# A change to a kernel

A Trainium2 kernel in raw Bass. Each change is traced through the code before it is run; then its result is given, and at the end why.

## The inputs

From the reference program:

~~~python
kernel_name = 'mk_decoder_preln_d1_seqx_r8_06d996'
~~~

The reference program's inputs, by name, type and shape:

~~~text
x: float32 [4, 256, 256]
ctx_1024: float32 [4, 256, 128]
L0_attn_Wq: float32 [256, 256]
L0_attn_Wk: float32 [256, 256]
L0_attn_Wv: float32 [256, 256]
L0_attn_Wo: float32 [256, 256]
L0_xattn_Wq: float32 [128, 128]
L0_xattn_bq: float32 [128]
L0_xattn_Wk: float32 [128, 128]
L0_xattn_bk: float32 [128]
L0_ffn_router_w: float32 [256, 64]
L0_ffn_router_bias: float32 [64]
L0_ffn_wg: float32 [64, 256, 64]
L0_ffn_wu: float32 [64, 256, 64]
L0_ffn_wd: float32 [64, 64, 256]
L0_ffn_swg: float32 [2, 256, 256]
L0_ffn_swu: float32 [2, 256, 256]
L0_ffn_swd: float32 [2, 256, 256]
~~~

## The kernel

This version passes the check below. Parts that the changes do not touch are left out, as marked.

~~~python
from contextlib import ExitStack
import concourse.bass as bass
from concourse import mybir
P = 128
ALU = mybir.AluOpType
ACT = mybir.ActivationFunctionType
F32 = mybir.dt.float32
BF16 = mybir.dt.bfloat16
I32 = mybir.dt.int32
U32 = mybir.dt.uint32
AX = mybir.AxisListType
HEADS = 16
EPS = 1e-5
MASKED = -1e30
TOP = 4
PARTS = 6
MISC_BANKS = 4
GROUP = 8
Y_SLOTS = 4
PT_SLOTS = 8
ROW_SLOTS = 4
SKIPPED = 8192
def stage_order(batches):
    order = [("ln1_stats", 0), ("ln1_apply", 0), ("x_weights",)]
    last = batches - 1
    for k in range(batches + 2):
        if k <= last:
            order += [("x_turn", k), ("qk", k, 0), ("qk", k, 1), ("v", k)]
            if k < last:
                order += [("ln1_stats", k + 1), ("ln1_apply", k + 1)]
        if 1 <= k <= last + 1:
            order += [("m_turn", k - 1), ("ctx_turn", k - 1), ("ctx_qk", k - 1)]
        if k <= last:
            order += [("stack", k, t, x, half) for t in range(2) for x in range(2) for half in range(2)]
        fill = {}
        if k >= 2:
            fill = {0: [("o_back", k - 2, 0), ("o_back", k - 2, 1)], 2: [("o_turn", k - 2)], 4: [("wo", k - 2), ("ln2_stats", k - 2)],
                    6: [("ln2_apply", k - 2), ("ln2_turn", k - 2)], 8: [("xattn", k - 2), ("ln3_stats", k - 2)],
                    10: [("ln3_apply", k - 2), ("ln3_turn", k - 2)], 12: [("router", k - 2)], 14: [("choose", k - 2)]}
        if 1 <= k <= last + 1:
            fill.setdefault(1, []).append(("energy", k - 1))
            fill.setdefault(7, []).append(("att_turn", k - 1))
        if k == last + 2:
            fill[1] = [("sh_up", 0)]
            fill[3] = [("sh_up", 1)]
            fill[5] = [("sh_up", 2)]
            fill[7] = [("sh_up", 3)]
            fill[9] = [("sh_down", 0), ("sh_down", 1)]
            fill[11] = [("sh_down", 2)]
            fill[13] = [("sh_down", 3)]
        for h in range(HEADS):
            if k <= last:
                order.append(("scores", k, h))
            if 1 <= k <= last + 1:
                order.append(("probs", k - 1, h))
                if h % 2 == 1:
                    order.append(("causal", k - 1, h // 2))
                if h % 4 == 1 and h > 4:
                    order.append(("pv", k - 1, h // 4 - 1))
            order += fill.get(h, [])
        if k <= last:
            order.append(("m_parts", k))
        if 1 <= k <= last + 1:
            order.append(("pv", k - 1, HEADS // 4 - 1))
    order += [("rank",), ("sh_up", 4), ("starts",), ("sh_up", 5), ("tiles",), ("positions",)]
    order += [("sh_up", 6), ("sh_up", 7)] + [("sh_down", T) for T in range(4, 8)]
    return order
IN_MISC = ("x_weights", "x_turn", "qk", "v", "m_turn", "ctx_turn", "ctx_qk", "stack", "energy", "att_turn",
           "o_back", "o_turn", "wo", "ln2_turn", "xattn", "ln3_turn", "router", "pv", "sh_down", "rank", "starts", "tiles")
def decoder_layer(nc, x, ctx, wq, wk, wv, wo, xwq, xbq, xwk, xbk, rw, rb, wg, wu, wd, swg, swu, swd, out):
    B, S, D = x.shape
    C = ctx.shape[2]
    E, _, F = wg.shape
    SH, _, HS = swg.shape
    DK = D // HEADS
    N = B * S
    NT = N // P
    TB = S // P
    DC = D // P
    HC = SH * HS // P
    PAIRS = N * TOP
    MAX_TILES = -(-(PAIRS // P + E) // GROUP) * GROUP
    MIN_LAST = (PAIRS // P - 1) // GROUP
    MAX_LAST = MAX_TILES // GROUP - 1
    ROW = D + 2
    SCALE = float(DK) ** -0.5
    assert TB == 2 and DC == 2 and C == P and HEADS * DK == D and F * 2 == P and D == 2 * P and HC == 4
    ORDER = stage_order(B)
    MISC = {s: i for i, s in enumerate([s for s in ORDER if s[0] in IN_MISC])}
    with ExitStack() as stack:
        def sb(name, shape, dt=F32):
            return stack.enter_context(nc.sbuf_tensor("sb_" + name, shape, dt))
        def sem(name):
            return stack.enter_context(nc.semaphore(name))
        def bank(name):
            return stack.enter_context(nc.psum_tensor("ps_" + name, [P, 512], F32))
# ... lines 97 to 99 left out
        rows_dram = nc.dram_tensor("rows_scratch", (PAIRS + P, ROW), F32, kind="Internal").ap()
        y_dram = nc.dram_tensor("y_scratch", (PAIRS, D), F32, kind="Internal").ap()
        shared_region = sb("attention_or_down", [P, E * D])
        at = [0]
        def part(words):
            at[0] += words
            return shared_region[:, at[0] - words:at[0]]
        stacks = [part(2 * HEADS * S // 2).bitcast(BF16).rearrange("p (x h t) -> p x h t", x=2, h=HEADS) for _ in range(2)]
        pt = part(PT_SLOTS * 3 * P).rearrange("p (s c) -> p s c", s=PT_SLOTS)
        stk = [part(HEADS * PARTS * DK).bitcast(BF16).rearrange("p (x h r d) -> p x h r d", x=2, h=HEADS, r=PARTS)
               for _ in range(2)]
        v_ones = [part(TB * HEADS * 32).rearrange("p (t h j) -> p t h j", t=TB, h=HEADS) for _ in range(2)]
# ... lines 112 to 120 left out
        flat = sb("flat", [P, NT, D])
# ... lines 122 to 124 left out
        row_out = rows_or_at[:, :].rearrange("p (s r) -> p s r", s=ROW_SLOTS)
# ... lines 126 to 135 left out
        ctx_qk = early[:, 1536:2048].rearrange("p (x t) -> p x t", x=2)
# ... lines 137 to 146 left out
        ident = sb("ident", [P, P])
        ident_b = sb("ident_b", [P, P], BF16)
        mask_b = sb("mask_b", [P, 2, P], BF16)
        before_b = sb("before_b", [P, P], BF16)
        ones_b = sb("ones_b", [P, P], BF16)
        ones = sb("ones", [P, P])
        before = sb("before", [E, E])
        upto = sb("upto", [E, E])
        iota_e = sb("iota_e", [P, E])
        iota_t = sb("iota_t", [P, MAX_TILES])
        iota_p = sb("iota_p", [P, 1])
        neg_half = sb("neg_half", [P, 2])
        pair_info = sb("pair_info", [P, NT * TOP, 2])
# ... lines 160 to 220 left out
        rows_filled = sem("rows_filled")
        row_sent = [sem(f"row_sent{i}") for i in range(ROW_SLOTS)]
# ... lines 223 to 228 left out
        def misc_take(eng, s):
            i = MISC[s]
            if i >= MISC_BANKS:
                eng.wait_ge(misc_free[i % MISC_BANKS], i // MISC_BANKS)
            return misc[i % MISC_BANKS]
        def misc_wait(eng, s):
            i = MISC[s]
            eng.wait_ge(misc_full[i % MISC_BANKS], i // MISC_BANKS + 1)
            return misc[i % MISC_BANKS]
        def full(s):
            return misc_full[MISC[s] % MISC_BANKS]
        def free(s):
            return misc_free[MISC[s] % MISC_BANKS]
        def as_bf16(b):
            return b[:, :].bitcast(BF16)
        def key_blocks(blocks, h):
            v = blocks.rearrange("p (a c) -> p a c", a=3)
            return (v[:, 1::-1, :], v[:, 2, :]) if h % 2 == 0 else (v[:, 1:3, :], v[:, 0, :])
        block = stack.enter_context(nc.Block())
        NG = HEADS // 4
        @block.sync
        def _(sp):
# ... lines 251 to 258 left out
            sp.dma_start(x_bias[:, 1:2], xbk.rearrange("(p o) -> p o", o=1)).then_inc(xb_in, 16)
            sp.dma_start(w_o[:, :, :], wo.rearrange("(c p) n -> p c n", p=P)).then_inc(wo_in, 16)
            sp.dma_start(r_w[:, :, :], rw.rearrange("(c p) n -> p c n", p=P)).then_inc(r_in, 16)
            sp.dma_start(r_bias[:, :], rb.rearrange("(o e) -> o e", o=1).broadcast_to([P, E])).then_inc(r_in, 16)
# ... lines 263 to 267 left out
            def load_experts(n):
                nonlocal loads
                for e0, i, w in late[loads:loads + n]:
                    sp.dma_start(gate_up[:, e0:e0 + 8, i, :], w[e0:e0 + 8].rearrange("e (p c) f -> p e (c f)", p=P)).then_inc(gu_in, 16)
                loads += n
# ... lines 273 to 283 left out
            sp.wait_ge(ln1_ok, 2 * B)
            sp.dma_start(rows_dram[PAIRS:PAIRS + P, :], flat[:, :, :].rearrange("p t d -> p (t d)")[:, 0:ROW]).then_inc(tail_in, 16)
            for e0 in range(0, E, 16):
                sp.dma_start(down_w[:, e0:e0 + 16, :], wd[e0:e0 + 16].rearrange("e f n -> f e n")).then_inc(dw_in, 16)
            for i in range(ROW_SLOTS):
                sp.wait_ge(row_sent[i], 16 * NT * TOP // ROW_SLOTS)
            sp.wait_ge(tail_in, 16)
            sp.wait_ge(tiles_ok, 1)
            sp.wait_ge(down_done, NT)
            last = nc.sync.value_load(tile_i[0:1, 2 * MAX_TILES:2 * MAX_TILES + 1], min_val=MIN_LAST, max_val=MAX_LAST)
            groups = last + 1
            def load_rows(j, i):
                first = nc.sync.value_load(tile_i[0:1, bass.ds(i + MAX_TILES, 1)], min_val=0, max_val=PAIRS)
                if not isinstance(i, int):
                    sp.wait_ge(turned, i - GROUP + 1)
                    sp.wait_ge(pair_here, i - GROUP + 1)
                sp.dma_start(row_in[:, j, :], rows_dram[bass.ds(first, P), :]).then_inc(row_here[j], 16)
# ... lines 301 to 305 left out
            for j in range(Y_SLOTS):
                sp.wait_ge(y_sent[j], groups * (16 * GROUP // Y_SLOTS))
            for T in range(NT):
                sp.dma_start(y_back[:, T, :, :], y_dram[T * P * TOP:(T + 1) * P * TOP, :].rearrange("(p k) n -> p k n", k=TOP)) \
                    .then_inc(y_loaded[T], 16)
            for T in range(NT):
                sp.wait_ge(sum_ok, T + 1)
                b, t = divmod(T, TB)
                sp.dma_start(out[b, t * P:(t + 1) * P, :], xres[:, T, :]).then_inc(stored, 16)
            sp.wait_ge(stored, 16 * NT)
        @block.tensor
        def _(pe):
            def turn(dst, src, idm, s, last):
                ins = pe.transpose(dst, src, idm)
                if last:
                    ins.then_inc(full(s), 1)
            def turn_feat(s, src):
                b = misc_take(pe, s)
                for c in range(DC):
                    for t in range(TB):
                        turn(b[:, (c * TB + t) * P:(c * TB + t + 1) * P], src[:, t, c * P:(c + 1) * P], ident[:, :], s,
                             c == DC - 1 and t == TB - 1)
            pe.wait_ge(consts, 1)
            for s in ORDER:
                stage, a = s[0], s[1:]
                if stage == "x_weights":
                    pe.wait_ge(xw_in, 32)
                    b = misc_take(pe, s)
                    for i in range(2):
                        turn(b[:, i * P:(i + 1) * P], x_w[:, i, :], ident[:, :], s, i == 1)
                elif stage == "x_turn":
                    pe.wait_ge(ln1_ok, a[0] + 1)
                    turn_feat(s, flat[:, a[0] * TB:(a[0] + 1) * TB, :])
                elif stage == "qk":
                    k, t = a
                    if k == 0 and t == 0:
# ... lines 342 to 347 left out
                elif stage == "v":
                    b = misc_take(pe, s)
                    for t in range(TB):
                        for c in range(DC):
                            ins = pe.matmul(b[:, t * D:(t + 1) * D], x_t[:, c, t * P:(t + 1) * P], w_qkv[:, c, 2 * D:3 * D],
                                            start=c == 0, stop=c == DC - 1)
                    ins.then_inc(full(s), 1)
                elif stage == "stack":
                    k, t, xx, half = a
                    pe.wait_ge(stk_ok, 2 * k + t + 1)
                    pe.wait_ge(stk3_ok, 2 * k + t + 1)
                    b = as_bf16(misc_take(pe, s))
                    for i in range(8):
                        ins = pe.transpose(b[0:PARTS * DK, i * P:(i + 1) * P],
                                           stk[t][:, xx, half * 8 + i, :, :].rearrange("p r d -> p (r d)"), ident_b[:, :])
                    ins.then_inc(full(s), 1)
                elif stage == "scores":
                    k, h = a
                    n = k * HEADS + h
# ... lines 367 to 369 left out
                    if n >= 2:
                        pe.wait_ge(scores_used, n - 1)
                    sq, b = stacks[k % 2], score_banks[n % 2]
                    R = PARTS * DK
                    pe.matmul(b[:, 0:2 * P], sq[0:R, 0, h, P:2 * P], sq[0:R, 1, h, :], start=True, stop=False, skip_group_check=True)
                    pe.matmul(b[:, 2 * P:3 * P], sq[0:R, 0, h, 0:P], sq[0:R, 1, h, 0:P], start=False, stop=False, skip_group_check=True)
                    pe.matmul(b[:, P:3 * P], ident_b[:, :], mask_b[:, :, :].rearrange("p a b -> p (a b)"),
                              start=False, stop=True, skip_group_check=True).then_inc(scores_full, 1)
                elif stage == "m_turn":
                    k, = a
                    pe.wait_ge(m_part_ok, k + 1)
                    b = as_bf16(misc_take(pe, s))
                    for t in range(TB):
                        turn(b[0:3 * HEADS, t * P:(t + 1) * P], m_part[:, t, :, :].rearrange("p r h -> p (r h)"), ident_b[:, :], s, t == 1)
                elif stage == "probs":
                    k, h = a
# ... lines 386 to 391 left out
                    R = PARTS * DK + 3
# ... lines 393 to 472 left out
                elif stage == "router":
# ... lines 474 to 478 left out
                    for t in range(TB):
                        T = k * TB + t
# ... lines 481 to 500 left out
                elif stage == "sh_down":
                    T, = a
# ... lines 503 to 518 left out
                elif stage == "starts":
# ... lines 520 to 525 left out
                    pe.matmul(b[0:E, 1:2], before[:, :], cnt[:, 0:1], start=True, stop=True)
                    pe.matmul(b[:, 64:64 + E], wide[:, 0, :], before[:, :], start=True, stop=True).then_inc(full(s), 1)
                elif stage == "tiles":
                    pe.wait_ge(span_ok, 2)
                    b = misc_take(pe, s)
                    M = MAX_TILES
                    pe.matmul(b[:, 0:M], ones[0:E, :], in_tile[:, 0, :], start=True, stop=True)
                    pe.matmul(b[:, M:2 * M], wide[:, 1, :], in_tile[:, 1, :], start=True, stop=True)
                    pe.matmul(b[:, 2 * M:3 * M], wide[:, 2, :], in_tile[:, 1, :], start=True, stop=True)
                    pe.matmul(b[:, 3 * M:3 * M + 1], ones[0:E, :], cnt[:, 1:2], start=True, stop=True).then_inc(full(s), 1)
            pe.wait_ge(tiles_ok, 1)
            for i in range(MISC_BANKS):
# ... lines 538 to 545 left out
            def read_expert(j, i):
                nc.tensor.reg_load(expert[j], tile_i[0:1, bass.ds(i, 1)])
            def expert_of(j):
                return nc.tensor.snap(expert[j], min_val=0, max_val=E - 1)
            def turn_rows(q, j, i):
                pe.wait_ge(row_here[j], q * 16 + 16)
                rows = row_in[:, j, 0:D].rearrange("p (m c) -> p c m", c=DC)
                pe.transpose(xt_b[j % 2][:, 0:P], rows[:, 0, :], ident[:, :])
                pe.transpose(xt_b[j % 2][:, P:2 * P], rows[:, 1, :], ident[:, :]).then_inc(turned, 1)
            def gate_and_up(j, i):
                e = expert_of(j)
                pe.wait_ge(xt_here, i + 1)
                b = gu_b[j % 2]
                for c in range(DC):
                    ins = pe.matmul(b[:, 0:2 * F], xt_in[:, j % 2, c, :], gate_up[:, bass.ds(e, 1), :, c * F:(c + 1) * F],
                                    start=c == 0, stop=c == DC - 1)
                ins.then_inc(gu_done, 1)
            def turn_h(j, i):
                here = i + 1 if isinstance(i, int) else nc.tensor.to_reg(i + 1)
                pe.wait_ge(tiles_ok, 1)
                pe.wait_ge(h_here, here)
                pe.transpose(ht_b[j % 2][0:F, 0:P], h_in[:, j % 2, :], ident[:, :]).then_inc(h_turned, 1)
            def down(j, i):
                e = expert_of(j)
                pe.wait_ge(ht_here, i + 1)
                if not isinstance(i, int) or i >= 2:
                    pe.wait_ge(y_here, i - 1)
                pe.matmul(y_b[j % 2][:, 0:D], ht_in[:, j % 2, :], down_w[:, bass.ds(e, 1), :], start=True, stop=True).then_inc(y_done, 1)
# ... lines 574 to 598 left out
        def _(eng):
            A = nc.scalar
            def load_context(b_):
                eng.dma_start(ctx_sb, ctx[b_].rearrange("(t p) c -> p t c", p=P)).then_inc(ctx_in, 16)
            load_context(0)
            for s in ORDER:
                stage, a = s[0], s[1:]
                if stage == "x_weights":
                    b = misc_wait(eng, s)
                    A.copy(x_wt[:, :, :], b[:, 0:2 * C].rearrange("p (x c) -> p x c", x=2)).then_inc(xwt_ok, 1)
                    eng.wait_ge(xwt_ok, 1)
                    eng.sem_inc(free(s), 1)
                elif stage == "x_turn":
                    k, = a
                    b = misc_wait(eng, s)
                    if k >= 1:
                        misc_wait(eng, ("v", k - 1))
                    A.copy(x_t, b[:, :].rearrange("p (c t) -> p c t", c=DC)).then_inc(xt_ok, 1)
                    eng.wait_ge(xt_ok, k + 1)
                    eng.sem_inc(free(s), 1)
                elif stage == "qk":
# ... lines 620 to 622 left out
                    if n >= 1:
                        eng.wait_ge(stk_ok, n)
                    A.copy(part1, b[:, :]).then_inc(part1_ok, 1)
                elif stage == "v":
                    k, = a
# ... lines 628 to 630 left out
                    if k == 0:
                        eng.wait_ge(consts, 1)
                    A.copy(v_ones[k % 2][:, :, :, 0:DK], b[:, :].rearrange("p (t h d) -> p t h d", t=TB, h=HEADS)).then_inc(v_ok, 1)
                    eng.wait_ge(v_ok, k + 1)
                    eng.sem_inc(free(s), 1)
                elif stage == "stack":
                    k, t, xx, half = a
                    if half == 1:
# ... lines 639 to 641 left out
                        A.copy(stacks[k % 2][0:PARTS * DK, xx, 8:16, t * P:(t + 1) * P],
                               b[0:PARTS * DK, :].rearrange("p (h t) -> p h t", h=8)).then_inc(stack_ok_a, 1)
                        eng.wait_ge(stack_ok_a, 4 * k + 2 * t + xx + 1)
                        eng.sem_inc(free(s), 1)
                elif stage == "m_turn":
                    k, = a
                    b = as_bf16(misc_wait(eng, s))
                    if k >= 1:
                        eng.wait_ge(m_rows, 48 * k)
                    A.copy(m_t[:, :], b[0:3 * HEADS, 0:S]).then_inc(mt_ok, 1)
                    eng.wait_ge(mt_ok, k + 1)
                    eng.sem_inc(free(s), 1)
                    for r in range(3):
                        eng.dma_start(stacks[k % 2][96 + r:97 + r, 0, :, :], m_t[HEADS * r:HEADS * (r + 1), :]).then_inc(m_rows, 16)
                elif stage == "probs":
                    k, h = a
# ... lines 658 to 662 left out
                elif stage == "pv":
# ... lines 664 to 666 left out
                    if g == 0 and k >= 1:
                        misc_wait(eng, ("o_back", k - 1, 1))
                    A.copy(o_t[:, g, :], b[:, 0:S]).then_inc(ot_ok, 1)
                    eng.wait_ge(ot_ok, NG * k + g + 1)
                    eng.sem_inc(free(s), 1)
                elif stage in ("o_turn", "ln2_turn"):
# ... lines 673 to 675 left out
                    if n >= 2:
                        misc_wait(eng, ("wo", k) if stage == "ln2_turn" else ("xattn", k - 1))
                    A.copy(feat[:, :, :], b[:, :].rearrange("p (c t) -> p c t", c=DC)).then_inc(feat_ok, 1)
                    eng.wait_ge(feat_ok, n)
                    eng.sem_inc(free(s), 1)
                elif stage == "ctx_turn":
                    k, = a
                    b = misc_wait(eng, s)
                    if k >= 1:
                        misc_wait(eng, ("ctx_qk", k - 1))
                    A.copy(ctx_t, b[:, 0:S]).then_inc(ctxt_ok, 1)
                    eng.wait_ge(ctxt_ok, k + 1)
                    eng.sem_inc(free(s), 1)
                    if k + 1 < B:
                        load_context(k + 1)
                elif stage == "ctx_qk":
                    k, = a
                    if k == 0:
                        eng.wait_ge(xb_in, 32)
                    b = misc_wait(eng, s)
                    if k >= 1:
                        misc_wait(eng, ("energy", k - 1))
                    A.activation(ctx_qk[:, 0, :], b[:, 0:S], ACT.Identity, bias=x_bias[:, 0:1])
                    A.activation(ctx_qk[:, 1, :], b[:, S:2 * S], ACT.Identity, bias=x_bias[:, 1:2]).then_inc(ctxqk_ok, 1)
                    eng.wait_ge(ctxqk_ok, k + 1)
                    eng.sem_inc(free(s), 1)
                elif stage == "energy":
                    k, = a
                    eng.wait_ge(emax_ok, k + 1)
                    b = misc_wait(eng, s)
                    if k >= 1:
                        misc_wait(eng, ("att_turn", k - 1))
                    for t in range(TB):
                        ins = A.activation(att[:, t, :], b[:, t * S:(t + 1) * S], ACT.Exp, bias=e_max[:, 2 + t:3 + t],
                                           accum_out=e_sum[:, t:t + 1])
                    ins.then_inc(esum_ok, 1)
                    eng.wait_ge(esum_ok, k + 1)
                    eng.sem_inc(free(s), 1)
                elif stage == "att_turn":
                    k, = a
                    b = misc_wait(eng, s)
                    if k >= 2:
                        misc_wait(eng, ("xattn", k - 2))
                    A.copy(att_t[:, k % 2, :, :], b[:, :].rearrange("p (c m) -> p c m", c=DC)).then_inc(attt_ok, 1)
                    eng.wait_ge(attt_ok, k + 1)
                    eng.sem_inc(free(s), 1)
                elif stage == "ln3_turn":
                    k, = a
                    b = misc_wait(eng, s)
                    A.copy(flat_t[:, :, k * S:(k + 1) * S], b[:, :].rearrange("p (c t) -> p c t", c=DC)).then_inc(flatt_ok, 1)
                    eng.wait_ge(flatt_ok, k + 1)
                    eng.sem_inc(free(s), 1)
                elif stage == "router":
                    k, = a
                    eng.wait_ge(logits_ok, k + 1)
# ... lines 731 to 733 left out
                        ins = A.activation(expd[:, t, :], logits[:, t, :], ACT.Exp, bias=r_max[:, t:t + 1], accum_out=r_sum[:, t:t + 1])
                    ins.then_inc(expd_ok, 1)
                elif stage == "sh_up":
                    i, = a
                    eng.wait_ge(up_full, i + 1)
                    if i >= 2:
                        eng.wait_ge(hid_ok, i - 1)
                    b = (score_banks, prob_banks)[i % 2][0]
                    A.activation(sil[:, i % 2, :], b[:, :], ACT.Silu).then_inc(sil_ok, 1)
            eng.wait_ge(info_ok, B)
            misc_wait(eng, ("xattn", B - 1))
            for n in range(NT * TOP):
                T, slot = n // TOP, n % ROW_SLOTS
                if n >= ROW_SLOTS:
                    eng.wait_ge(row_sent[slot], 16 * (n // ROW_SLOTS))
                A.copy(row_out[:, slot, 0:D], flat[:, T, :])
                A.copy(row_out[:, slot, D:ROW], pair_info[:, n, :]).then_inc(rows_filled, 1)
            eng.wait_ge(tiles_ok, 1)
            last = nc.scalar.value_load(tile_i[0:1, 2 * MAX_TILES:2 * MAX_TILES + 1], min_val=MIN_LAST, max_val=MAX_LAST)
            groups = last + 1
            gu_b, y_b = prob_banks, misc[2:4]
            SENT = 16 * GROUP // Y_SLOTS
            def silu(j, i):
                eng.wait_ge(gu_done, i + 1)
                if not isinstance(i, int) or i >= 2:
                    eng.wait_ge(h_here, i - 1)
                A.activation(sil_in[:, j % 2, :], gu_b[j % 2][:, 0:F], ACT.Silu).then_inc(sil_here, 1)
            def weigh(q, j, i):
                eng.wait_ge(y_done, i + 1)
                if not isinstance(i, int) or i >= Y_SLOTS:
                    eng.wait_ge(y_sent[j % Y_SLOTS], q * SENT + j // Y_SLOTS * 16)
                A.activation(y_out[:, j % Y_SLOTS, :], y_b[j % 2][:, 0:D], ACT.Copy, scale=pair_w[:, j:j + 1]).then_inc(y_here, 1)
# ... lines 766 to 782 left out
        def _(eng):
            V = nc.vector
            steps = [0]
            def then(ins):
                steps[0] += 1
                ins.then_inc(dve, 1)
                eng.wait_ge(dve, steps[0])
            def stats(k, b_):
                for t in range(TB):
                    ins = V.bn_stats(bn[:, t, :], xres[:, b_ * TB + t, :])
                then(ins)
                for t in range(TB):
                    ins = V.bn_aggr(mv[:, t, :], bn[:, t, :])
                then(ins)
                V.tensor_scalar(mv[:, :, 1], mv[:, :, 1], EPS, None, ALU.add).then_inc(var_ok, 1)
            norm = [0]
            def apply(b_, dst, done):
                norm[0] += 1
                eng.wait_ge(rstd_ok, norm[0])
                for t in range(TB):
                    ins = V.tensor_scalar(dst[:, t, :], xres[:, b_ * TB + t, :], mv[:, t, 0:1], rstd[:, t:t + 1],
                                          ALU.subtract, ALU.mult)
                ins.then_inc(done, 1)
            res = [0]
            for s in ORDER:
                stage, a = s[0], s[1:]
                if stage in ("ln1_stats", "ln2_stats", "ln3_stats"):
                    k, = a
                    if stage == "ln1_stats":
                        eng.wait_ge(x_in[k], 16)
                    stats(stage, k)
                elif stage == "ln1_apply":
                    k, = a
                    apply(k, flat[:, k * TB:(k + 1) * TB, :], ln1_ok)
                elif stage == "ln2_apply":
                    apply(a[0], tok, tok_ok)
                elif stage == "ln3_apply":
                    k, = a
                    apply(k, flat[:, k * TB:(k + 1) * TB, :], ln1_ok)
                elif stage == "qk":
                    k, t = a
                    n = 2 * k + t
                    eng.wait_ge(part1_ok, n + 1)
                    b = misc_wait(eng, s)
                    if n >= 1:
                        eng.wait_ge(stk3_ok, n)
                    V.tensor_tensor(rest, b[:, :], part1, ALU.subtract).then_inc(rest_ok, 1)
                    eng.wait_ge(rest_ok, n + 1)
                    eng.sem_inc(free(s), 1)
                    V.tensor_copy(part2, rest).then_inc(part2_ok, 1)
                    if k >= 1:
                        misc_wait(eng, ("stack", k - 1, t, 1, 1))
                    p1 = part1.rearrange("p (x h d) -> p x h d", x=2, h=HEADS)
                    p2 = part2.rearrange("p (x h d) -> p x h d", x=2, h=HEADS)
                    q_, k_ = stk[t][:, 0], stk[t][:, 1]
                    for r in range(3):
                        V.tensor_copy(q_[:, :, r, :], p1[:, 0])
                    for r in (0, 3, 5):
                        V.tensor_copy(k_[:, :, r, :], p1[:, 1])
                    eng.wait_ge(part2_ok, n + 1)
                    for r in (3, 4):
                        V.tensor_copy(q_[:, :, r, :], p2[:, 0])
                    for r in (1, 4):
                        ins = V.tensor_copy(k_[:, :, r, :], p2[:, 1])
                    ins.then_inc(stk_ok, 1)
                elif stage == "stack":
                    k, t, xx, half = a
                    if half == 0:
                        b = as_bf16(misc_wait(eng, s))
                        if k >= 2:
                            eng.wait_ge(probs_full, HEADS * (k - 1))
                        V.tensor_copy(stacks[k % 2][0:PARTS * DK, xx, 0:8, t * P:(t + 1) * P],
                                      b[0:PARTS * DK, :].rearrange("p (h t) -> p h t", h=8)).then_inc(stack_ok_d, 1)
                        eng.wait_ge(stack_ok_d, 4 * k + 2 * t + xx + 1)
                        eng.sem_inc(free(s), 1)
                elif stage == "scores":
                    k, h = a
# ... lines 860 to 863 left out
                elif stage == "m_parts":
                    k, = a
                    eng.wait_ge(scores_used, HEADS * (k + 1))
                    if k >= 1:
                        misc_wait(eng, ("m_turn", k - 1))
                    V.tensor_scalar(m_neg[:, 0, :], m_raw[:, :, 2], -1.0, None, ALU.mult)
                    then(V.tensor_tensor(m_neg[:, 1, :], m_raw[:, :, 0], m_raw[:, :, 1], ALU.max))
# ... lines 871 to 873 left out
                    then(V.tensor_copy(m_part[:, :, 1, :], m_rest[:, :, :]))
                    V.tensor_tensor(m_part[:, :, 2, :], m_rest[:, :, :], m_part[:, :, 1, :], ALU.subtract).then_inc(m_part_ok, 1)
                elif stage == "o_back":
                    k, t = a
                    b = misc_wait(eng, s)
                    heads = b[:, :].rearrange("p (h j) -> p h j", j=32)
                    if t == 0 and k >= 1:
                        misc_wait(eng, ("ln2_turn", k - 1))
                    then(V.reciprocal(o_rec[:, :], heads[:, :, DK]))
                    ins = V.tensor_tensor(tok[:, t, :].rearrange("p (h d) -> p h d", h=HEADS), heads[:, :, 0:DK],
# ... lines 884 to 923 left out
                elif stage == "choose":
# ... lines 925 to 934 left out
                    eng.wait_ge(expd_ok, k + 1)
                    misc_wait(eng, ("ln2_turn", k))
                    for t in range(TB):
                        ins = V.tensor_tensor(prod[:, t], chosen[:, T0 + t, :, :], expd[:, t, :].unsqueeze(1).to_broadcast([P, TOP, E]), ALU.mult)
# ... lines 939 to 948 left out
                elif stage == "sh_up":
# ... lines 950 to 952 left out
                    if i == HC:
                        misc_wait(eng, ("sh_down", 3))
                    b = (score_banks, prob_banks)[i % 2][1]
                    V.tensor_tensor(hid[:, j, :], b[:, :], sil[:, i % 2, :], ALU.mult).then_inc(hid_ok, 1)
                elif stage == "sh_down":
                    T, = a
# ... lines 959 to 991 left out
                elif stage == "tiles":
                    M = MAX_TILES
# ... lines 994 to 1016 left out
            def take_rows(q, j, i):
                eng.wait_ge(row_here[j], q * 16 + 16)
                if not isinstance(i, int):
                    eng.wait_ge(y_sent[j % Y_SLOTS], q * (16 * GROUP // Y_SLOTS) + 16 * (j // Y_SLOTS - 1))
                V.tensor_copy(pair_w[:, j:j + 1], row_in[:, j, D + 1:D + 2])
                V.tensor_tensor(pair_i[:, j:j + 1], row_in[:, j, D:D + 1], penalty[:, bass.ds(i, 1)], ALU.add).then_inc(pair_here, 1)
            def keep_turned(j, i):
                eng.wait_ge(turned, i + 1)
                V.tensor_copy(xt_in[:, j % 2, :, :], xt_b[j % 2][:, 0:2 * P].rearrange("p (c t) -> p c t", c=DC)).then_inc(xt_here, 1)
            def hidden(j, i):
                eng.wait_ge(sil_here, i + 1)
                V.tensor_tensor(h_in[:, j % 2, :], gu_b[j % 2][:, F:2 * F], sil_in[:, j % 2, :], ALU.mult).then_inc(h_here, 1)
            def keep_h(j, i):
                eng.wait_ge(h_turned, i + 1)
                if not isinstance(i, int) or i >= 2:
                    eng.wait_ge(y_done, i - 1)
                V.tensor_copy(ht_in[:, j % 2, :], ht_b[j % 2][0:F, 0:P]).then_inc(ht_here, 1)
# ... lines 1034 to 1050 left out
            keep_h(-1, end - 1)
            for T in range(NT):
                eng.wait_ge(y_loaded[T], 16)
                then(V.tensor_tensor(y_back[:, T, 0:2, :], y_back[:, T, 0:2, :], y_back[:, T, 2:4, :], ALU.add))
                then(V.tensor_tensor(y_back[:, T, 0, :], y_back[:, T, 0, :], y_back[:, T, 1, :], ALU.add))
                V.tensor_tensor(xres[:, T, :], xres[:, T, :], y_back[:, T, 0, :], ALU.add).then_inc(sum_ok, 1)
        @block.gpsimd
        def _(eng):
            G = nc.gpsimd
            steps = [0]
            def then(ins):
                steps[0] += 1
                ins.then_inc(pool, 1)
                eng.wait_ge(pool, steps[0])
            G.memset(ident[:, :], 0.0)
            G.memset(mask_b[:, :, :], 0.0)
            G.memset(ones[:, :], 1.0)
            G.memset(ones_b[:, :], 1.0)
            G.memset(neg_half[:, :], -0.5)
            for v in v_ones:
                then(G.memset(v[:, :, :, DK:32], 1.0))
            for st in stacks:
                then(G.memset(st[96:99, 1, :, :], 1.0))
            then(G.memset(iota_p[:, :], 0.0))
            G.affine_select(out=ident[:, :], in_=ident[:, :], pattern=[[-1, P]], compare_op=ALU.not_equal, fill=1.0, base=0, channel_multiplier=1)
            G.affine_select(out=mask_b[:, :, :], in_=mask_b[:, :, :], pattern=[[0, 2], [-1, P]], compare_op=ALU.is_ge, fill=MASKED, base=0,
                            channel_multiplier=1)
            then(G.affine_select(out=before_b[:, :], in_=ones_b[:, :], pattern=[[1, P]], compare_op=ALU.is_gt, fill=0.0, base=0,
                                 channel_multiplier=-1))
            G.affine_select(out=before[:, :], in_=ones[0:E, 0:E], pattern=[[1, E]], compare_op=ALU.is_gt, fill=0.0, base=0, channel_multiplier=-1)
            then(G.affine_select(out=upto[:, :], in_=ones[0:E, 0:E], pattern=[[1, E]], compare_op=ALU.is_ge, fill=0.0, base=0,
                                 channel_multiplier=-1))
            then(G.tensor_copy(ident_b[:, :], ident[:, :]))
            eng.sem_inc(consts, 1)
            def iotas():
                G.iota(iota_e[:, :], pattern=[[1, E]], base=0, channel_multiplier=0, allow_small_or_imprecise_dtypes=True)
                G.iota(iota_t[:, :], pattern=[[1, MAX_TILES]], base=0, channel_multiplier=0, allow_small_or_imprecise_dtypes=True)
                G.iota(iota_p[:, :], pattern=[[0, 1]], base=0, channel_multiplier=1, allow_small_or_imprecise_dtypes=True)
                then(G.iota(pair_info[:, :, 0].rearrange("p (t k) -> p t k", t=NT), pattern=[[P * TOP, NT], [1, TOP]], base=0,
                            channel_multiplier=TOP, allow_small_or_imprecise_dtypes=True))
                eng.sem_inc(iota_ok, 1)
            norm = 0
            for s in ORDER:
                stage, a = s[0], s[1:]
                if stage in ("ln1_stats", "ln2_stats", "ln3_stats"):
                    norm += 1
                    eng.wait_ge(var_ok, norm)
                    G.tensor_tensor(rstd[:, :], mv[:, :, 1], neg_half[:, :], ALU.pow).then_inc(rstd_ok, 1)
                    if norm == 1:
                        iotas()
                elif stage == "qk":
                    k, t = a
                    n = 2 * k + t
                    eng.wait_ge(part2_ok, n + 1)
                    if k >= 1:
                        misc_wait(eng, ("stack", k - 1, t, 1, 1))
                    r_ = rest.rearrange("p (x h d) -> p x h d", x=2, h=HEADS)
                    p2 = part2.rearrange("p (x h d) -> p x h d", x=2, h=HEADS)
                    G.tensor_tensor(stk[t][:, 0, :, 5, :], r_[:, 0], p2[:, 0], ALU.subtract)
                    G.tensor_tensor(stk[t][:, 1, :, 2, :], r_[:, 1], p2[:, 1], ALU.subtract).then_inc(stk3_ok, 1)
                elif stage == "causal":
                    k, i = a
                    eng.wait_ge(probs_used, k * HEADS + 2 * i + 2)
                    lo = (2 * i) % PT_SLOTS
                    v = pt[:, lo:lo + 2, :].rearrange("p s c -> p (s c)")[:, P:5 * P].rearrange("p (a c) -> p a c", a=4)
                    G.affine_select(out=v, in_=v, pattern=[[0, 4], [1, P]], compare_op=ALU.is_ge, fill=0.0, base=0,
                                    channel_multiplier=-1).then_inc(causal_ok, 1)
            eng.wait_ge(pos_ok, 1)
            for n in range(NT * TOP):
                slot = n % ROW_SLOTS
                eng.wait_ge(rows_filled, n + 1)
                G.indirect_dma_start(rows_dram, bass.IndirectOffsetOnAxis(pos_i[:, n:n + 1], 0), row_out[:, slot, :], None) \
                    .then_inc(row_sent[slot], 16)
            last = nc.gpsimd.value_load(tile_i[0:1, 2 * MAX_TILES:2 * MAX_TILES + 1], min_val=MIN_LAST, max_val=MAX_LAST)
            groups = last + 1
            bound = nc.gpsimd.to_reg(PAIRS - 1)
            def send(j, i):
                here = i + 1 if isinstance(i, int) else nc.gpsimd.to_reg(i + 1)
                eng.wait_ge(pos_ok, 1)
                eng.wait_ge(y_here, here)
                G.indirect_dma_start(y_dram, bass.IndirectOffsetOnAxis(pair_i[:, j:j + 1], 0), y_out[:, j % Y_SLOTS, :], None,
                                     bounds_check=bound, oob_is_err=False).then_inc(y_sent[j % Y_SLOTS], 16)
# ... lines 1133 to 1137 left out
_INS = ['x', 'ctx_1024', 'L0_attn_Wq', 'L0_attn_Wk', 'L0_attn_Wv', 'L0_attn_Wo', 'L0_xattn_Wq', 'L0_xattn_bq', 'L0_xattn_Wk',
        'L0_xattn_bk', 'L0_ffn_router_w', 'L0_ffn_router_bias', 'L0_ffn_wg', 'L0_ffn_wu', 'L0_ffn_wd', 'L0_ffn_swg', 'L0_ffn_swu',
        'L0_ffn_swd']
def kernel(**inputs):
# ... lines 1142 to 1146 left out
    for name in _INS:
        a = np.ascontiguousarray(inputs[name])
        arrays[f"in_{name}"] = a
        args.append(nc.dram_tensor(f"in_{name}", a.shape, mybir.dt.from_np(a.dtype), kind="ExternalInput").ap())
    args.append(nc.dram_tensor("out_0", arrays["in_x"].shape, F32, kind="ExternalOutput").ap())
# ... lines 1152 to 1155 left out
~~~

## The check

Each version is built for the chip and then run in the instruction-level simulator with its race detector on. The run must end, and the outputs must be finite and agree with the reference within bounds. A version can fail by a data race, a semaphore race, a deadlock, NaN or inf, wrong values, a read of memory that it has not written, or a refusal by the build. The simulator fills memory that was never written with NaN and refuses most reads of bytes that still belong to an earlier tile.

## Change 1, to the kernel above

~~~diff
--- before.py
+++ after.py
@@ -11,59 +11,73 @@
 AX = mybir.AxisListType
 HEADS = 16
 EPS = 1e-5
+TOP = 4
 MASKED = -1e30
-TOP = 4
 PARTS = 6
 MISC_BANKS = 4
 GROUP = 8
 Y_SLOTS = 4
 PT_SLOTS = 8
-ROW_SLOTS = 4
+ROW_SLOTS = TOP
 SKIPPED = 8192
 def stage_order(batches):
-    order = [("ln1_stats", 0), ("ln1_apply", 0), ("x_weights",)]
     last = batches - 1
-    for k in range(batches + 2):
-        if k <= last:
-            order += [("x_turn", k), ("qk", k, 0), ("qk", k, 1), ("v", k)]
-            if k < last:
-                order += [("ln1_stats", k + 1), ("ln1_apply", k + 1)]
-        if 1 <= k <= last + 1:
-            order += [("m_turn", k - 1), ("ctx_turn", k - 1), ("ctx_qk", k - 1)]
+    order = [("ln1_stats", 0), ("ln1_apply", 0), ("x_turn", 0), ("qk", 0, 0), ("stack_parts", 0, 0), ("qk", 0, 1), ("stack_parts", 0, 1),
+             ("x_weights",)]
+    for k in range(batches + 1):
+        if k >= 1:
+            order.append(("m_turn", k - 1))
         if k <= last:
             order += [("stack", k, t, x, half) for t in range(2) for x in range(2) for half in range(2)]
-        fill = {}
+            order.append(("v", k))
+        fill = {h: [] for h in range(HEADS)}
+        if k < last:
+            fill[0] += [("ln1_stats", k + 1)]
+            fill[1] += [("ln1_apply", k + 1)]
+            fill[3] += [("x_turn", k + 1)]
+            fill[5] += [("qk", k + 1, 0)]
+            fill[7] += [("stack_parts", k + 1, 0)]
+            fill[9] += [("qk", k + 1, 1)]
+            fill[11] += [("stack_parts", k + 1, 1)]
+        if 1 <= k <= last + 1:
+            fill[2] += [("ctx_turn", k - 1)]
+            fill[4] += [("ctx_qk", k - 1)]
+            fill[6] += [("energy", k - 1)]
+            fill[8] += [("energy_exp", k - 1)]
+            fill[12] += [("att_turn", k - 1)]
+        if k >= 3:
+            fill[0] += [("choose", k - 3)]
         if k >= 2:
-            fill = {0: [("o_back", k - 2, 0), ("o_back", k - 2, 1)], 2: [("o_turn", k - 2)], 4: [("wo", k - 2), ("ln2_stats", k - 2)],
-                    6: [("ln2_apply", k - 2), ("ln2_turn", k - 2)], 8: [("xattn", k - 2), ("ln3_stats", k - 2)],
-                    10: [("ln3_apply", k - 2), ("ln3_turn", k - 2)], 12: [("router", k - 2)], 14: [("choose", k - 2)]}
-        if 1 <= k <= last + 1:
-            fill.setdefault(1, []).append(("energy", k - 1))
-            fill.setdefault(7, []).append(("att_turn", k - 1))
-        if k == last + 2:
-            fill[1] = [("sh_up", 0)]
-            fill[3] = [("sh_up", 1)]
-            fill[5] = [("sh_up", 2)]
-            fill[7] = [("sh_up", 3)]
-            fill[9] = [("sh_down", 0), ("sh_down", 1)]
-            fill[11] = [("sh_down", 2)]
-            fill[13] = [("sh_down", 3)]
+            fill[0] += [("o_back", k - 2, 0)]
+            fill[1] += [("o_back", k - 2, 1)]
+            fill[3] += [("o_turn", k - 2)]
+            fill[5] += [("wo", k - 2), ("ln2_stats", k - 2)]
+            fill[7] += [("ln2_apply", k - 2), ("ln2_turn", k - 2)]
+            fill[9] += [("xattn", k - 2), ("ln3_stats", k - 2)]
+            fill[11] += [("ln3_apply", k - 2), ("ln3_turn", k - 2)]
+            fill[14] += [("router", k - 2)]
         for h in range(HEADS):
             if k <= last:
                 order.append(("scores", k, h))
-            if 1 <= k <= last + 1:
+            if k >= 1:
                 order.append(("probs", k - 1, h))
                 if h % 2 == 1:
                     order.append(("causal", k - 1, h // 2))
                 if h % 4 == 1 and h > 4:
                     order.append(("pv", k - 1, h // 4 - 1))
-            order += fill.get(h, [])
+            order += fill[h]
         if k <= last:
             order.append(("m_parts", k))
-        if 1 <= k <= last + 1:
+        if k >= 1:
             order.append(("pv", k - 1, HEADS // 4 - 1))
-    order += [("rank",), ("sh_up", 4), ("starts",), ("sh_up", 5), ("tiles",), ("positions",)]
-    order += [("sh_up", 6), ("sh_up", 7)] + [("sh_down", T) for T in range(4, 8)]
+    b = last
+    order += [("choose", b - 1), ("o_back", b, 0), ("o_back", b, 1), ("o_turn", b), ("wo", b), ("ln2_stats", b), ("ln2_apply", b), ("sh_up", 0), ("ln2_turn", b),
+              ("xattn", b), ("ln3_stats", b), ("ln3_apply", b), ("sh_up", 1), ("ln3_turn", b), ("router", b), ("sh_up", 2), ("choose", b),
+              ("rank",), ("starts",), ("tiles",), ("positions",)]
+    order += [("rows", 0), ("sh_up", 3), ("rows", 1)] + [("sh_down", T) for T in range(4)] + [("rows", 2)]
+    for j in range(4):
+        order += [("sh_up", 4 + j), ("rows", 3 + j)]
+    order += [("rows", 7)] + [("sh_down", T) for T in range(4, 8)]
     return order
 IN_MISC = ("x_weights", "x_turn", "qk", "v", "m_turn", "ctx_turn", "ctx_qk", "stack", "energy", "att_turn",
            "o_back", "o_turn", "wo", "ln2_turn", "xattn", "ln3_turn", "router", "pv", "sh_down", "rank", "starts", "tiles")
@@ -325,7 +339,7 @@
                     for t in range(TB):
                         turn(b[:, (c * TB + t) * P:(c * TB + t + 1) * P], src[:, t, c * P:(c + 1) * P], ident[:, :], s,
                              c == DC - 1 and t == TB - 1)
-            pe.wait_ge(consts, 1)
+            pe.wait_ge(ident_ok, 1)
             for s in ORDER:
                 stage, a = s[0], s[1:]
                 if stage == "x_weights":
@@ -354,6 +368,8 @@
                     ins.then_inc(full(s), 1)
                 elif stage == "stack":
                     k, t, xx, half = a
+                    if k == 0:
+                        pe.wait_ge(consts, 1)
                     pe.wait_ge(stk_ok, 2 * k + t + 1)
                     pe.wait_ge(stk3_ok, 2 * k + t + 1)
                     b = as_bf16(misc_take(pe, s))
@@ -699,10 +715,10 @@
                     A.activation(ctx_qk[:, 1, :], b[:, S:2 * S], ACT.Identity, bias=x_bias[:, 1:2]).then_inc(ctxqk_ok, 1)
                     eng.wait_ge(ctxqk_ok, k + 1)
                     eng.sem_inc(free(s), 1)
-                elif stage == "energy":
+                elif stage == "energy_exp":
                     k, = a
                     eng.wait_ge(emax_ok, k + 1)
-                    b = misc_wait(eng, s)
+                    b = misc_wait(eng, ("energy", k))
                     if k >= 1:
                         misc_wait(eng, ("att_turn", k - 1))
                     for t in range(TB):
@@ -710,7 +726,7 @@
                                            accum_out=e_sum[:, t:t + 1])
                     ins.then_inc(esum_ok, 1)
                     eng.wait_ge(esum_ok, k + 1)
-                    eng.sem_inc(free(s), 1)
+                    eng.sem_inc(free(("energy", k)), 1)
                 elif stage == "att_turn":
                     k, = a
                     b = misc_wait(eng, s)
@@ -740,14 +756,16 @@
                         eng.wait_ge(hid_ok, i - 1)
                     b = (score_banks, prob_banks)[i % 2][0]
                     A.activation(sil[:, i % 2, :], b[:, :], ACT.Silu).then_inc(sil_ok, 1)
-            eng.wait_ge(info_ok, B)
-            misc_wait(eng, ("xattn", B - 1))
-            for n in range(NT * TOP):
-                T, slot = n // TOP, n % ROW_SLOTS
-                if n >= ROW_SLOTS:
-                    eng.wait_ge(row_sent[slot], 16 * (n // ROW_SLOTS))
-                A.copy(row_out[:, slot, 0:D], flat[:, T, :])
-                A.copy(row_out[:, slot, D:ROW], pair_info[:, n, :]).then_inc(rows_filled, 1)
+                elif stage == "rows":
+                    T, = a
+                    if T == 0:
+                        eng.wait_ge(info_ok, B)
+                        misc_wait(eng, ("xattn", B - 1))
+                    for slot in range(TOP):
+                        if T >= 1:
+                            eng.wait_ge(row_sent[slot], 16 * T)
+                        A.copy(row_out[:, slot, 0:D], flat[:, T, :])
+                        A.copy(row_out[:, slot, D:ROW], pair_info[:, T * TOP + slot, :]).then_inc(rows_filled, 1)
             eng.wait_ge(tiles_ok, 1)
             last = nc.scalar.value_load(tile_i[0:1, 2 * MAX_TILES:2 * MAX_TILES + 1], min_val=MIN_LAST, max_val=MAX_LAST)
             groups = last + 1
@@ -830,20 +848,23 @@
                     eng.wait_ge(rest_ok, n + 1)
                     eng.sem_inc(free(s), 1)
                     V.tensor_copy(part2, rest).then_inc(part2_ok, 1)
+                elif stage == "stack_parts":
+                    k, t = a
+                    n = 2 * k + t
                     if k >= 1:
                         misc_wait(eng, ("stack", k - 1, t, 1, 1))
                     p1 = part1.rearrange("p (x h d) -> p x h d", x=2, h=HEADS)
                     p2 = part2.rearrange("p (x h d) -> p x h d", x=2, h=HEADS)
+                    def three(v):
+                        return v.unsqueeze(2).to_broadcast([P, HEADS, 3, DK])
+                    def two(v):
+                        return v.unsqueeze(2).to_broadcast([P, HEADS, 2, DK])
                     q_, k_ = stk[t][:, 0], stk[t][:, 1]
-                    for r in range(3):
-                        V.tensor_copy(q_[:, :, r, :], p1[:, 0])
-                    for r in (0, 3, 5):
-                        V.tensor_copy(k_[:, :, r, :], p1[:, 1])
+                    V.tensor_copy(q_[:, :, 0:3, :], three(p1[:, 0]))
+                    V.tensor_copy(k_[:, :, 2:5, :], three(p1[:, 1]))
                     eng.wait_ge(part2_ok, n + 1)
-                    for r in (3, 4):
-                        V.tensor_copy(q_[:, :, r, :], p2[:, 0])
-                    for r in (1, 4):
-                        ins = V.tensor_copy(k_[:, :, r, :], p2[:, 1])
+                    V.tensor_copy(q_[:, :, 3::2, :], two(p2[:, 0]))
+                    ins = V.tensor_copy(k_[:, :, 1::4, :], two(p2[:, 1]))
                     ins.then_inc(stk_ok, 1)
                 elif stage == "stack":
                     k, t, xx, half = a
@@ -1062,26 +1083,29 @@
                 steps[0] += 1
                 ins.then_inc(pool, 1)
                 eng.wait_ge(pool, steps[0])
-            G.memset(ident[:, :], 0.0)
-            G.memset(mask_b[:, :, :], 0.0)
-            G.memset(ones[:, :], 1.0)
-            G.memset(ones_b[:, :], 1.0)
             G.memset(neg_half[:, :], -0.5)
-            for v in v_ones:
-                then(G.memset(v[:, :, :, DK:32], 1.0))
-            for st in stacks:
-                then(G.memset(st[96:99, 1, :, :], 1.0))
-            then(G.memset(iota_p[:, :], 0.0))
-            G.affine_select(out=ident[:, :], in_=ident[:, :], pattern=[[-1, P]], compare_op=ALU.not_equal, fill=1.0, base=0, channel_multiplier=1)
-            G.affine_select(out=mask_b[:, :, :], in_=mask_b[:, :, :], pattern=[[0, 2], [-1, P]], compare_op=ALU.is_ge, fill=MASKED, base=0,
-                            channel_multiplier=1)
-            then(G.affine_select(out=before_b[:, :], in_=ones_b[:, :], pattern=[[1, P]], compare_op=ALU.is_gt, fill=0.0, base=0,
-                                 channel_multiplier=-1))
-            G.affine_select(out=before[:, :], in_=ones[0:E, 0:E], pattern=[[1, E]], compare_op=ALU.is_gt, fill=0.0, base=0, channel_multiplier=-1)
-            then(G.affine_select(out=upto[:, :], in_=ones[0:E, 0:E], pattern=[[1, E]], compare_op=ALU.is_ge, fill=0.0, base=0,
-                                 channel_multiplier=-1))
-            then(G.tensor_copy(ident_b[:, :], ident[:, :]))
-            eng.sem_inc(consts, 1)
+            then(G.memset(ident[:, :], 0.0))
+            then(G.affine_select(out=ident[:, :], in_=ident[:, :], pattern=[[-1, P]], compare_op=ALU.not_equal, fill=1.0, base=0,
+                                 channel_multiplier=1))
+            eng.sem_inc(ident_ok, 1)
+            def constants():
+                G.memset(mask_b[:, :, :], 0.0)
+                G.memset(ones[:, :], 1.0)
+                G.memset(ones_b[:, :], 1.0)
+                then(G.tensor_copy(ident_b[:, :], ident[:, :]))
+                for v in v_ones:
+                    then(G.memset(v[:, :, :, DK:32], 1.0))
+                for st in stacks:
+                    then(G.memset(st[96:99, 1, :, :], 1.0))
+                then(G.memset(iota_p[:, :], 0.0))
+                G.affine_select(out=mask_b[:, :, :], in_=mask_b[:, :, :], pattern=[[0, 2], [-1, P]], compare_op=ALU.is_ge, fill=MASKED, base=0,
+                                channel_multiplier=1)
+                then(G.affine_select(out=before_b[:, :], in_=ones_b[:, :], pattern=[[1, P]], compare_op=ALU.is_gt, fill=0.0, base=0,
+                                     channel_multiplier=-1))
+                G.affine_select(out=before[:, :], in_=ones[0:E, 0:E], pattern=[[1, E]], compare_op=ALU.is_gt, fill=0.0, base=0, channel_multiplier=-1)
+                then(G.affine_select(out=upto[:, :], in_=ones[0:E, 0:E], pattern=[[1, E]], compare_op=ALU.is_ge, fill=0.0, base=0,
+                                     channel_multiplier=-1))
+                eng.sem_inc(consts, 1)
             def iotas():
                 G.iota(iota_e[:, :], pattern=[[1, E]], base=0, channel_multiplier=0, allow_small_or_imprecise_dtypes=True)
                 G.iota(iota_t[:, :], pattern=[[1, MAX_TILES]], base=0, channel_multiplier=0, allow_small_or_imprecise_dtypes=True)
@@ -1097,6 +1121,7 @@
                     eng.wait_ge(var_ok, norm)
                     G.tensor_tensor(rstd[:, :], mv[:, :, 1], neg_half[:, :], ALU.pow).then_inc(rstd_ok, 1)
                     if norm == 1:
+                        constants()
                         iotas()
                 elif stage == "qk":
                     k, t = a
@@ -1106,8 +1131,8 @@
                         misc_wait(eng, ("stack", k - 1, t, 1, 1))
                     r_ = rest.rearrange("p (x h d) -> p x h d", x=2, h=HEADS)
                     p2 = part2.rearrange("p (x h d) -> p x h d", x=2, h=HEADS)
-                    G.tensor_tensor(stk[t][:, 0, :, 5, :], r_[:, 0], p2[:, 0], ALU.subtract)
-                    G.tensor_tensor(stk[t][:, 1, :, 2, :], r_[:, 1], p2[:, 1], ALU.subtract).then_inc(stk3_ok, 1)
+                    G.tensor_tensor(stk[t][:, 0, :, 4, :], r_[:, 0], p2[:, 0], ALU.subtract)
+                    G.tensor_tensor(stk[t][:, 1, :, 0, :], r_[:, 1], p2[:, 1], ALU.subtract).then_inc(stk3_ok, 1)
                 elif stage == "causal":
                     k, i = a
                     eng.wait_ge(probs_used, k * HEADS + 2 * i + 2)
~~~

### Trace

1. The hunks in order.
 - Constants: `TOP` moves up and `ROW_SLOTS = TOP` is still 4.
 - `stage_order`: loop of `batches + 1` trips plus a tail; new stages `stack_parts`, `energy_exp`, `rows`.
 - PE: start wait becomes `ident_ok`; `consts` is awaited at `stack` with k == 0.
 - ACT: the exp moves to `energy_exp`, releasing the bank of `("energy", k)`; row filling becomes stage `rows`.
 - DVE: the second half of `qk` becomes `stack_parts`, with four broadcast copies instead of ten.
 - Pool: `neg_half` and `ident` first, the rest in `constants()` after the first `rstd`; third parts go to rows 4 and 0 of `stk`.

2. Do the new `stk` rows still give the six products? Before, q was p1,p1,p1,p2,p2,p3 and k was p1,p2,p3,p1,p2,p1. After, `q_[:, :, 0:3]`=p1, `3::2` of 6 gives rows 3,5=p2, Pool writes row 4=p3. For k, `2:5`=p1, `1::4` gives rows 1,5=p2, Pool row 0=p3. Row by row: p1p3, p1p2, p1p1, p2p1, p3p1, p2p2. The old set was p1p1, p1p2, p1p3, p2p1, p2p2, p3p1. It is the same set in another order, and the matmul sums over it. DVE and Pool rows are disjoint and cover 0..5.

3. Operand shapes: `p1[:, 0]` is [P,16,16]; `unsqueeze(2).to_broadcast([P, HEADS, 3, DK])` matches `q_[:, :, 0:3, :]` [P,16,3,16]; `3::2` and `1::4` each give 2. Partitions come from dim 0 and only a source repeats. The shapes agree.

4. Is `part1` or `part2` overwritten between `qk` and `stack_parts`? B = NT/TB = 4, since `rows` runs T=0..7. ACT's `qk` n waits `stk_ok` n, incremented by the last copy of `stack_parts` n-1, which precedes it in ORDER (fill 7 before fill 9; fill 11 before the next trip's fill 5). DVE writes `rest` n only after `stk3_ok` n, so Pool has read `rest` and `part2`. DVE reads `part2` after `part2_ok`, n+1. For k≥1 both DVE and Pool wait for `("stack", k-1, t, 1, 1)`, placed at the start of the same loop trip, so PE is done with `stk[t]`. Each read is fenced.

5. Does the early `x_turn(k+1)` at fill 3 overwrite `x_t` too soon? `v(k)` now follows the stack stages at the start of trip k, and ACT runs `misc_wait(("v", k - 1))` for the next `x_turn`. `qk(k,*)` precedes `v(k)` on PE. Covered, including `x_turn(1)`, which waits for `v(0)`.

6. `ln1_ok` counts both LN1 and LN3 applies. Could an LN3 increment satisfy an `x_turn` wait? LN1 applies come at setup, then k=0,1,2 at h=1. The first LN3 apply is at k=2, h=11. The first four increments are still the four LN1 ones. `mv`/`rstd` pairs also stay unnested: 0/1, 5/7, 9/11, and the tail is sequential.

7. Can the energy bank, held longer, stall the ring of four? In a middle trip, k=2, after `energy` at h=6 PE takes `ln2_turn` (+1, h=7), `pv` (+2, h=9), `qk` (+3), `xattn` (+4). The +4 take waits for the bank's release. ACT releases it in `energy_exp` at h=8, after its `ln2_turn`. That needs `emax_ok` from DVE's earlier stage and the old `att_turn`. Everything needed precedes in ORDER. `free(("energy", k))` names the right bank, because `energy_exp` is not in `IN_MISC`. DVE's `energy` body is left out; whether it waits for `esum_ok` there is not shown.

8. Are the K-stacks reused safely? `stack(k)` on DVE waits `probs_full` for 16*(k-1), i.e. probs through k-2, which ran in trip k-1. `m_turn(k-1)` follows `m_parts(k-1)` at the end of the preceding trip; its DMA into rows 96..98 of x=0 touches neither the memset x=1 rows nor rows 0..95. `m_t` reuse waits `m_rows` 48*k, all three full DMAs of each earlier batch.

9. Does moving `choose` by a trip expose a buffer? At k=3, h=0, `choose(0)` precedes `o_back(1,0)` in DVE order; the tail has `choose(2)` before `o_back(3,0)`. It also precedes `router(1)` at h=14, whose `logits_ok` lets ACT rewrite `expd`. DVE's `choose` first waits `expd_ok` k+1. The inner lines are left out, but one choose runs between successive routers, as before.

10. Constants. `ident` is memset under `then`, selected under `then`, then `ident_ok` rises, so PE's fp32 transposes have it. `neg_half` has no wait of its own; the `ident` memset right after it is under `then`, and Pool's wait on that later increment covers the `neg_half` memset before `pow` reads it. In `constants()`, `ident_b`'s copy follows the awaited select, while `mask_b`, `ones` and `ones_b` memsets are followed by several awaited instructions before their selects read the same partitions. `consts` rises after the last `then`. PE first touches `ident_b`, `mask_b` at `stack(0,...)` or later; ACT's `v` at k=0 waits `consts`. Before that PE runs only `x_turn`, `qk` and `x_weights`, whose transposes use `ident`.

11. Could deferring `constants()` deadlock? Pool needs `var_ok` 1, which DVE gives after `x_in[0]`. PE's `x_turn(0)` waits for `ln1_ok`, which needs only `rstd`, signalled before `constants()`. Pool reaches `qk(0,0)` afterwards. No cycle.

12. Where is `ident_ok` created? The diff has no line for it; offsets between the first hunk and PE (59→73, 325→339) are both 14, so the declarations are unchanged. The semaphore block, lines 160 to 220, is left out, and `consts`, `var_ok` and most others sit there too. The printed lines cannot settle it; if it were absent the build would stop with a name error.

13. Rows. Slots: n = T*4+slot, n % 4 = slot, matching Pool. For T=1 ACT waits `row_sent[slot]` 16, T=7 waits 112; final totals are 128 = 16*32/4, as sync expects. Pool sends after `pos_ok`; `positions` precedes `rows 0` in ORDER, and Pool has no later stage. ACT stuck in `rows 1` is thus released by Pool alone, given `rows_filled` 4. `info_ok` B guarantees all `choose` and LN3 writes; `xattn(B-1)` frees the aliased region. The layout of `sil` and `hid` is left out, now live beside rows in flight.

14. The shared expert: `sh_up` 0..3 precede `sh_down` 0..3, which precede `sh_up 4`, where DVE's wait for `("sh_down", 3)` sits. No wait points forward. All scores, probs and pv precede `sh_up(0)`. `down_w` loads wait `ln1_ok` 8, reached by `ln3_apply(3)` in the tail, after `o_back(3)` and so after every attention read of the shared region.

15. Weighing: orders, counts, rows and lifetimes printed all close. The riskiest new access is the broadcast write of `stk` in `stack_parts`, closed by `misc_wait(eng, ("stack", k - 1, t, 1, 1))`. What remains is unseen: the declaration of `ident_ok` and a possible DVE wait inside `energy`. The forecast is a pass.

Verdict before the run: it passes the check (chance of passing: 71 in 100).

### Result

The version passed the check.

## Why change 1 passed

A near version deadlocked:

~~~text
DeadlockException: Deadlock detected!
simulate(): machine quiescent with 10 timeline(s) still parked — deadlock:
  Core 0: DVE waits for ACT, ACT waits for DVE.
  The program has branches, so an instruction said to be still to come may never run.
  Core 0: DVE is stuck at I-3502 (EventSemaphore, just before kernel.py:847): part1_ok (Sem131) is 1 and must be >= 2. ACT I-2620 (TensorCopy, kernel.py:641) would add 1, but ACT is stuck at it; 6 more instructions would add to it.
[cut]
~~~

From that version to this one:

~~~diff
--- before.py
+++ after.py
@@ -23,5 +23,5 @@
 def stage_order(batches):
     last = batches - 1
-    order = [("ln1_stats", 0), ("ln1_apply", 0), ("x_turn", 0), ("qk", 0, 0), ("qk", 0, 1), ("stack_parts", 0, 0), ("stack_parts", 0, 1),
+    order = [("ln1_stats", 0), ("ln1_apply", 0), ("x_turn", 0), ("qk", 0, 0), ("stack_parts", 0, 0), ("qk", 0, 1), ("stack_parts", 0, 1),
              ("x_weights",)]
     for k in range(batches + 1):
~~~

A place that one swap breaks is the order of the split stage in `stage_order`. ACT fills `part1` for qk number n only after `eng.wait_ge(stk_ok, n)`, and `stk_ok` is raised by the last copy of `stack_parts` n-1 on DVE. DVE's `qk` first needs `eng.wait_ge(part1_ok, n + 1)`. With one `part1`, DVE must therefore meet `stack_parts` n-1 before `qk` n. This rule comes from the code.

The passing order does so from the start: `("qk", 0, 0), ("stack_parts", 0, 0), ("qk", 0, 1)`. In the loop the fills keep it: `fill[5]` qk, `fill[7]` stack_parts, `fill[9]` qk, `fill[11]` stack_parts.

The near version put both `qk` entries first. DVE then sat at `part1_ok` 1, needing 2, while ACT, owing that increment, was itself stuck; likely it stood at `stk_ok` >= 1, which only the later `("stack_parts", 0, 0)` on DVE could raise. The message prints "DVE waits for ACT, ACT waits for DVE"; the ACT wait's name is inferred from the code. Before the change, the copies stood inside DVE's `qk` branch, so the order could not be inverted.

The regrouped rows of `stk` also hold: they form the same six products in another order.

On a chip. No chip run of this version is shown, and a pass in the simulator leaves that open.

The trace in hindsight. The forecast was right. Step 4 decided it: it quotes ACT's wait on `stk_ok` n and says `stack_parts` n-1 "precedes it in ORDER". Its listed evidence covers only the fills, not the opening pair where the near version hung, and it treats the wait as protection against overwriting, not as a possible cycle. Step 15 then ranks the `stk` write as riskiest, though the order is what a one-entry swap breaks.

The word "first" in step 9 goes further than the print: ten lines of `choose`, 925 to 934, are left out ahead of its wait on `expd_ok`. Step 12 left `ident_ok` open; the build and pass settle that it exists. Step 7's doubt about DVE in `energy` is settled by the run for deadlock and reported races. Steps 9, 13 and 14 rest partly on left-out lines, such as what raises `info_ok`.

To carry over. When a stage is split in two and a single buffer is handed back by the second half, check in the opening, the loop and the tail that each engine's order puts the second half of n-1 before the first half of n.
